# A change to a kernel

A Trainium2 kernel in raw Bass. Each change is traced through the code before it is run; then its result is given, and at the end why.

## The inputs

The reference program's inputs, by name, type and shape:

~~~text
x: float32 [2, 1024, 256]
cond_1024: float32 [2, 256]
L0_attn_Wq: float32 [256, 256]
L0_attn_Wk: float32 [256, 256]
L0_attn_Wv: float32 [256, 256]
L0_attn_conv_q: float32 [256, 4]
L0_attn_conv_k: float32 [256, 4]
L0_attn_conv_v: float32 [256, 4]
L0_attn_Wb: float32 [256, 4]
L0_attn_fir_s: float32 [256, 3]
L0_attn_fir_m: float32 [256, 15]
L0_attn_fir_l: float32 [256, 64]
L0_attn_gW1: float32 [5376, 512]
L0_attn_gb1: float32 [512]
L0_attn_gW2: float32 [512, 20]
L0_attn_gb2: float32 [20]
L0_attn_log_tau: float32 [4]
L0_attn_eps_logit: float32 [4, 5]
L0_attn_norm_w: float32 [64]
L0_attn_Wo: float32 [256, 256]
L0_cond2_W: float32 [256, 512]
L0_cond2_b: float32 [256]
L0_cond2_alpha: float32 [256]
L0_ffn_gate_w: float32 [8, 256]
L0_ffn_gate_b: float32 [8]
L0_ffn_w1: float32 [8, 1024, 256]
L0_ffn_b1: float32 [8, 1024]
L0_ffn_w2: float32 [8, 256, 1024]
L0_ffn_b2: float32 [8, 256]
~~~

## The kernel

This version passes the check below. Parts that the changes do not touch are left out, as marked.

~~~python
from collections import namedtuple
from contextlib import ExitStack
import numpy as np
import concourse.bass as bass
from concourse import mybir
F32 = mybir.dt.float32
ALU = mybir.AluOpType
ACT = mybir.ActivationFunctionType
AX = mybir.AxisListType
P = 128
B, T, D = 2, 1024, 256
C = D // P
J = C * B
H, DV = 4, 64
NP = 5
NS = 4
SUB = 4
# ... lines 18 to 22 left out
CH = 64
CHUNKS = T // CH
HF = 512
E, EH = 8, 1024
N = 512
# ... lines 28 to 30 left out
EARLY = 3
# ... lines 32 to 34 left out
def load_and_spike(nc, d, m):
# ... lines 36 to 38 left out
    UNITS = PARTS * J
    RING = J
    HALF = float(1.5 * 2 ** 23)
    I16 = mybir.dt.int16
    with ExitStack() as own:
        sb = lambda n, s, t=F32: own.enter_context(nc.sbuf_tensor("spike_" + n, s, t))
        sem = lambda n: m.early.enter_context(nc.semaphore("spike_" + n))
# ... lines 46 to 66 left out
        CHUNKS = W_TILES // W_CHUNK
# ... lines 68 to 76 left out
        w_in = [sem(f"gate_w_in{i}") for i in range(2)]
# ... lines 78 to 102 left out
        def _(act):
            act.wait_ge(edge_set, 2 * RING + 3)
            act.wait_ge(x_in, 5 * 16)
            def slope(u):
                if u >= 2:
                    act.wait_ge(summed, u - 1)
                nc.scalar.activation(rate4[u % 2][:], x_of(u), ACT.Relu, scale=float(SUB * DT)).then_inc(rated4, 1)
# ... lines 110 to 116 left out
            def first_count(u):
# ... lines 118 to 121 left out
                nc.scalar.activation(count[i][:, 2:].rearrange("p (t s) -> p s t", s=SUB), line[u % 2][:], ACT.Relu,
                                     bias=mid[:]).then_inc(rounded, 1)
# ... lines 124 to 159 left out
        def _(pe):
            pe.wait_ge(x_in, 5 * 16)
            for ch in range(CHUNKS):
                pe.wait_ge(w_in[ch % 2], 16 * (ch // 2 + 1))
                for i in range(W_CHUNK):
                    pair, a = divmod(ch * W_CHUNK + i, NS // 2)
                    at = P - 64 * a - pair
# ... lines 167 to 172 left out
        def _(dve):
# ... lines 174 to 177 left out
            def lines(u):
# ... lines 179 to 184 left out
                nc.vector.tensor_scalar(rate1[i][:], x_of(u), 0.0, DT, ALU.max, ALU.mult).then_inc(rated, 1)
# ... lines 186 to 238 left out
            with dve.If(wrong > 0):
                nc.vector.tensor_copy(v, v0[:]).then_inc(exact, 1)
                with dve.Fori(0, T) as t:
                    for k in range(SUB):
                        at = t * (6 * SUB + 1) + (6 * k + 1)
                        dve.wait_ge(exact, at)
                        nc.vector.scalar_tensor_tensor(u, m.xT[:, :, bass.ds(t, 1)].rearrange("p j o -> p (j o)"),
                                                       0.0, v, ALU.max, ALU.bypass).then_inc(exact, 1)
                        dve.wait_ge(exact, at + 1)
                        nc.vector.scalar_tensor_tensor(u, u, DT, v, ALU.mult, ALU.add).then_inc(exact, 1)
                        dve.wait_ge(exact, at + 2)
                        nc.vector.tensor_scalar(n, u, HALF, HALF, ALU.add, ALU.subtract).then_inc(exact, 1)
                        dve.wait_ge(exact, at + 3)
                        nc.vector.tensor_tensor(more, n, u, ALU.is_gt).then_inc(exact, 1)
                        dve.wait_ge(exact, at + 4)
                        nc.vector.tensor_tensor(s, n, more, ALU.subtract).then_inc(exact, 1)
                        dve.wait_ge(exact, at + 5)
                        nc.vector.tensor_tensor(v, u, s, ALU.subtract).then_inc(exact, 1)
                    nc.vector.tensor_scalar(m.hs[:, :, bass.ds(t, 1)].rearrange("p j o -> p (j o)"), s, PER_DT, None,
                                            ALU.mult).then_inc(exact, 1)
            dve.wait_ge(joined, 4)
def project(nc, d, m):
    with ExitStack() as own:
        sb = lambda n, s: own.enter_context(nc.sbuf_tensor("proj_" + n, s, F32))
        sem = lambda n: m.middle.enter_context(nc.semaphore("proj_" + n))
# ... lines 264 to 285 left out
        UNITS = [(i, j) for i in range(3) for j in range(J)]
# ... lines 287 to 293 left out
        def _(sp):
            for x in m.done_with:
                sp.sem_clear(x)
            for i, (a, cw) in enumerate(((d.Wq, d.conv_q), (d.Wk, d.conv_k), (d.Wv, d.conv_v))):
                sp.dma_start(w[:, i], a.rearrange("(c p) n -> p c n", p=P)).then_inc(w_in, 16)
                sp.dma_start(wc[:, i], cw.rearrange("(c p) n -> p c n", p=P)).then_inc(w_in, 16)
            sp.dma_start(wb4[:], d.Wb.rearrange("(c p) n -> p c n", p=P)).then_inc(w_in, 16)
            sp.dma_start(pick[:], d.c_pick).then_inc(w_in, 16)
            sp.dma_start(spread, d.c_spread).then_inc(w_in, 16)
        @block.tensor
        def _(pe):
            pe.wait_ge(w_in, 9 * 16)
# ... lines 306 to 341 left out
        def _(act):
# ... lines 343 to 351 left out
            for u in range(len(UNITS)):
# ... lines 353 to 358 left out
                if u == LAG + NORMED:
                    act.wait_ge(sum_ready, NORMED)
                    nc.scalar.activation(nrm[:], ps[0:ROWS, :], ACT.Sqrt, bias=m.eps6[0:ROWS, :]).then_inc(root_ready, 1)
# ... lines 362 to 364 left out
            for e in range(2):
                for half in range(2):
                    to = m.beta[e * DV:(e + 1) * DV].rearrange("p (i h) (c b) -> p i h c b", h=2, b=B)
                    nc.scalar.activation(to[:, :, half], by_head[half * DV:(half + 1) * DV, :, :, :, e],
                                         ACT.Sigmoid).then_inc(beta_ready, 1)
# ... lines 370 to 372 left out
        def _(dve):
            dve.wait_ge(w_in, 9 * 16)
            dve.wait_ge(padded, 1)
            for u, (i, j) in enumerate(UNITS):
# ... lines 377 to 381 left out
                nc.vector.tensor_scalar(out, pre[:, u % 2, 0:T], wc[:, i, c, 0:1], None, ALU.mult).then_inc(conv_step, 1)
                for k in range(1, KQ):
                    dve.wait_ge(conv_step, (KQ - 1) * u + k)
                    nc.vector.scalar_tensor_tensor(out, pre[:, u % 2, k:k + T], wc[:, i, c, k:k + 1], out,
                                                   ALU.mult, ALU.add).then_inc(conv_step if k < KQ - 1 else conv_ready, 1)
# ... lines 387 to 389 left out
            for g in range(GROUPS):
# ... lines 391 to 394 left out
                nc.vector.tensor_tensor(x, x, pb[g % 2][:], ALU.mult).then_inc(unit_ready, 1)
            dve.wait_ge(unit_ready, GROUPS)
def fir(nc, d, m):
# ... lines 398 to 403 left out
    RING = 3
    S_TAPS = FIR[0]
    with ExitStack() as own:
        sb = lambda n, s: own.enter_context(nc.sbuf_tensor("fir_" + n, s, F32))
        sem = lambda n: m.middle.enter_context(nc.semaphore("fir_" + n))
# ... lines 409 to 413 left out
        v_bank, y_bank, z_bank, s_bank = (
            [own.enter_context(nc.psum_tensor(f"fir_{n}_bank{i}", [P, N], F32)) for i in range(2)] for n in "vyzs")
# ... lines 416 to 440 left out
        def _(pool):
# ... lines 442 to 444 left out
            pool.wait_ge(short_ready, J)
# ... lines 446 to 451 left out
        def _(pe):
            for i in range(V_BANKS):
                if i >= 2:
                    pe.wait_ge(vt_ready, i - 1)
                for w in range(2 * i, 2 * i + 2):
                    b, t0 = w // CHUNKS, w % CHUNKS * CH
                    for c in range(C):
                        at = w % 2 * D + c * P
# ... lines 460 to 473 left out
            def turned(n):
# ... lines 475 to 481 left out
            def short_turned(i):
                pe.wait_ge(short_ready, J)
                if i >= 2:
                    pe.wait_ge(s_ready, i - 1)
                for a in range(2 * i, 2 * i + 2):
                    b, t0 = divmod(a * P, T)
                    for c in range(C):
                        at = a % 2 * D + c * P
# ... lines 490 to 499 left out
        def _(act):
# ... lines 501 to 504 left out
            def short_out(i):
                act.wait_ge(s_psum, i + 1)
                nc.scalar.copy(m.path[:, 2 * i:2 * i + 2, 0, :],
                               s_bank[i % 2][:].rearrange("p (a v) -> p a v", v=D)).then_inc(s_ready, 1)
# ... lines 509 to 517 left out
        def _(dve):
            dve.wait_ge(taps_in, 16)
            for j in range(J):
                out = short[:, j, :]
                nc.vector.tensor_scalar(out, m.v[:, j, FPAD - S_TAPS + 1:FPAD - S_TAPS + 1 + T], taps[:, j // B, 0:1], None,
                                        ALU.mult).then_inc(short_step, 1)
            for k in range(1, S_TAPS):
                off = FPAD - S_TAPS + 1 + k
                for j in range(J):
                    out = short[:, j, :]
                    dve.wait_ge(short_step, (k - 1) * J + j + 1)
                    nc.vector.scalar_tensor_tensor(out, m.v[:, j, off:off + T], taps[:, j // B, k:k + 1], out, ALU.mult,
                                                   ALU.add).then_inc(short_step if k < S_TAPS - 1 else short_ready, 1)
            dve.wait_ge(short_ready, J)
# ... lines 532 to 540 left out
def attend(nc, d, m):
    g = m.mix
    PH = NP * H
    HALF = CHUNKS // 2
    CJ = HALF * J
    BLK = CH // 2
    PER = N // BLK
    with ExitStack() as own:
        sb = lambda n, s: own.enter_context(nc.sbuf_tensor("delta_" + n, s, F32))
        sem = lambda n: m.whole.enter_context(nc.semaphore("delta_" + n))
# ... lines 551 to 560 left out
        turned = sb("turned", [P, CJ, BLK])
# ... lines 562 to 564 left out
        loc, kt, rest, us, state = ([sb(f"{n}{i}", [P, J, CH]) for i in range(2)]
                                    for n in ("loc", "kt", "rest", "us", "state"))
        bank = lambda n: own.enter_context(nc.psum_tensor("delta_" + n, [P, N], F32))
# ... lines 568 to 580 left out
        MIDS = CJ * BLK // N
# ... lines 582 to 586 left out
        def _(sp):
# ... lines 588 to 593 left out
            sp.dma_start(g.w1h[:], d.gW1[0:D, :].rearrange("(c p) n -> p c n", p=P)).then_inc(g.w1h_in, 16)
# ... lines 595 to 597 left out
        def _(pool):
# ... lines 599 to 605 left out
            for h in range(2):
                pool.wait_ge(turned_ready, h + 1)
                for x in range(2):
                    nc.gpsimd.tensor_copy(tt[blk(1, x), h * CJ:(h + 1) * CJ, x * BLK:(x + 1) * BLK],
                                          turned[blk(1, x)]).then_inc(tt_ready, 1)
        @block.tensor
        def _(pe):
# ... lines 613 to 631 left out
            def mids(h):
# ... lines 633 to 636 left out
                for g in range(MIDS):
                    for x in range(CJ // MIDS):
                        cj = g * CJ // MIDS + x
                        for e in range(2):
                            last = nc.tensor.matmul(p_bank[g][blk(e, 1), x * BLK:(x + 1) * BLK], off[h][blk(e, 0), cj, :],
                                                    top[blk(e, 0), cj, :], start=(x == 0), stop=True,
                                                    skip_group_check=True)
                    last.then_inc(mid_psum, 1)
            def lows(h):
                pe.wait_ge(turned_ready, h + 1)
                for g in range(MIDS):
                    pe.wait_ge(mid_ready, 2 * (h * MIDS + g) + 2)
                    for x in range(CJ // MIDS):
                        cj = g * CJ // MIDS + x
                        for e in range(2):
                            last = nc.tensor.matmul(p_bank[g][blk(e, 0), x * BLK:(x + 1) * BLK], mid[blk(e, 1), cj, :],
                                                    turned[blk(e, 1), cj, :], start=(x == 0), stop=True,
                                                    skip_group_check=True)
# ... lines 655 to 681 left out
            def change(n):
# ... lines 683 to 726 left out
        def _(act):
# ... lines 728 to 744 left out
            def low_out(h):
                for g in range(MIDS):
                    act.wait_ge(low_psum, h * MIDS + g + 1)
                    for e in range(2):
                        at = h * CJ + g * CJ // MIDS
                        nc.scalar.copy(tt[blk(e, 0), at:at + CJ // MIDS, BLK:],
                                       p_bank[g][blk(e, 0), :].rearrange("p (x i) -> p x i", i=BLK)).then_inc(low_ready, 1)
            def tt_out(h):
# ... lines 753 to 755 left out
                for x in range(2):
                    nc.scalar.copy(tt[blk(0, x), h * CJ:(h + 1) * CJ, x * BLK:(x + 1) * BLK],
                                   turned[blk(0, x)]).then_inc(tt_ready, 1)
# ... lines 759 to 773 left out
            nc.scalar.activation(tmp[:, 2, 0:H], tmp[:, 1, 0:H], ACT.Ln, bias=m.ones[:, 0:1]).then_inc(g.soft_exp, 1)
            nc.scalar.activation(tmp[:, 3, :], raw_in[:, 1, :], ACT.Sigmoid).then_inc(g.soft_exp, 1)
# ... lines 776 to 779 left out
            for n in range(CHUNKS):
                i, half = divmod(n, 2)
                act.wait_ge(r_psum, n + 1)
                nc.scalar.copy(rest[n % 2][:], r_bank).then_inc(rest_ready, 1)
# ... lines 784 to 787 left out
                if n < CHUNKS - 1:
                    act.wait_ge(s_psum, n + 1)
                    nc.scalar.copy(state[(n + 1) % 2][:], s_bank).then_inc(state_ready, 1)
# ... lines 791 to 803 left out
        def _(dve):
            dve.wait_ge(upto_in, 16)
            GROW = 2 * (BLK - 1)
            def fetch(h):
# ... lines 808 to 820 left out
                nc.vector.tensor_tensor(below[:], below[:], beta[:].unsqueeze(2).broadcast_to([P, BLK, BLK]),
                                        ALU.mult).then_inc(scaled, 1)
                dve.wait_ge(scaled, h + 1)
                dve.wait_ge(set_, 2 * h + 2)
            def grow(h, q):
# ... lines 826 to 829 left out
                nc.vector.tensor_tensor(more, below[:, q + 1:, q].unsqueeze(2).broadcast_to([P, left, w]),
                                        inv[:, q, 0:w].unsqueeze(1).broadcast_to([P, left, w]), ALU.mult).then_inc(grown_ready, 1)
                dve.wait_ge(grown_ready, h * (BLK - 1) + q + 1)
                nc.vector.tensor_tensor(inv[:, q + 1:, 0:w], inv[:, q + 1:, 0:w], more, ALU.subtract).then_inc(inv_ready, 1)
            def send(h):
                dve.wait_ge(inv_ready, (h + 1) * (BLK - 1))
                nc.vector.tensor_tensor(inv[:], inv[:], beta[:].unsqueeze(1).broadcast_to([P, BLK, BLK]),
                                        ALU.mult).then_inc(inv_scaled, 1)
# ... lines 838 to 844 left out
                nc.vector.transpose(turned[:].rearrange("p n r -> p r n"), inv[:]).then_inc(turned_ready, 1)
            def local(n):
                dve.wait_ge(l_psum, n + 1)
                nc.vector.tensor_tensor(loc[n % 2][:], l_bank, upto[:].unsqueeze(1).broadcast_to([P, J, CH]),
                                        ALU.mult).then_inc(loc_ready, 1)
            def sums(a):
                at = lambda x: g.st[:, a, x:x + EARLY * H]
# ... lines 852 to 855 left out
                nc.vector.tensor_reduce(at(32), by_head(sq[:, a % 2]), AX.X, ALU.add).then_inc(g.sums, 1)
            def temperature():
                tau = raw_in[:, 0, 0:H]
                dve.wait_ge(g.small_in, 32)
                nc.vector.tensor_scalar(tmp[:, 1, 0:H], tau, -1.0, None, ALU.mult).then_inc(g.small, 1)
                dve.wait_ge(g.small, 1)
                nc.vector.tensor_tensor(tmp[:, 0, 0:H], tmp[:, 1, 0:H], tau, ALU.max).then_inc(g.small, 1)
            def mix_constants():
# ... lines 864 to 867 left out
                nc.vector.tensor_scalar(g.eps[:], tmp[:, 3, :], 0.2, None, ALU.mult).then_inc(g.small, 1)
# ... lines 869 to 873 left out
                nc.vector.tensor_scalar(tmp[:, 2, 0:H], tmp[:, 1, 0:H], -1.0, 1.0, ALU.mult, ALU.add).then_inc(g.small, 1)
# ... lines 875 to 877 left out
                nc.vector.tensor_scalar(m.w1s[0:96, :], m.w1s[0:96, :], 1.0 / DV, None, ALU.mult).then_inc(g.w1s_scaled, 1)
# ... lines 879 to 903 left out
def mix_room(nc, m, life):
    g = Shared()
    PH = NP * H
    sb = lambda n, s: life.enter_context(nc.sbuf_tensor("mix_" + n, s, F32))
    sem = lambda n: m.whole.enter_context(nc.semaphore("mix_" + n))
# ... lines 909 to 916 left out
def mix(nc, d, m):
    TILES = N // P
    CHUNKS = B * T // N
    PH = NP * H
    g = m.mix
    with ExitStack() as own:
        sb = lambda n, s: own.enter_context(nc.sbuf_tensor("mix_" + n, s, F32))
        sem = lambda n: m.whole.enter_context(nc.semaphore("mix_" + n))
        sq = sb("path_sq", [P, 2, NP, D])
# ... lines 926 to 928 left out
        wo = sb("wo", [P, C, D])
# ... lines 930 to 934 left out
        o = sb("o", [P, TILES, D])
        o2 = sb("o2", [P, TILES, D])
# ... lines 937 to 939 left out
        bank = lambda n: own.enter_context(nc.psum_tensor(n, [P, N], F32))
        st_bank = bank("st_bank")
        lg_bank = bank("lg_bank")
        hid_bank = [bank(f"hid_bank{i}") for i in range(2)]
        ot_bank = [bank(f"ot_bank{i}") for i in range(2)]
        wo_bank = [bank(f"wo_bank{i}") for i in range(C)]
        names = ("g_in", "wo_scaled", "x_in", "sq_ready", "sq_sums", "norm_ready", "st_psum", "st_ready", "hid_psum", "gelu_ready",
                 "lg_psum", "soft", "shifted", "exp_ready", "probs_ready", "weighted", "adding", "mixed", "squared",
# ... lines 948 to 955 left out
        def _(sp):
# ... lines 957 to 963 left out
            for c in range(C):
                sp.dma_start(m.xT[:, c * B:(c + 1) * B, :], d.xT[c * P:(c + 1) * P]).then_inc(s.x_in, 16)
            sp.wait_ge(s.x_in, 16 * C)
        @block.gpsimd
        def _(pool):
            for a in range(CHUNKS * TILES):
# ... lines 970 to 973 left out
                nc.gpsimd.tensor_tensor(x, x, w, ALU.mult).then_inc(s.weighted, 1)
        @block.scalar
        def _(act):
# ... lines 977 to 987 left out
            def expo(n):
                act.wait_ge(s.shifted, 2 * n + 1)
                nc.scalar.activation(lg[:], lg[:], ACT.Exp).then_inc(s.exp_ready, 1)
            def norm(n):
                act.wait_ge(s.sq_sums, TILES * (n + 1))
                st = g.st[:, n * TILES:(n + 1) * TILES]
                nc.scalar.activation(st[:, :, 96:96 + PH], st[:, :, 32:32 + PH], ACT.Sqrt,
                                     bias=m.tiny[:]).then_inc(s.norm_ready, 1)
            def root(n):
# ... lines 997 to 999 left out
                nc.scalar.activation(rs[:], ms[:], ACT.Sqrt, bias=m.eps5[:], scale=1.0 / DV).then_inc(s.root_ready, 1)
            def turned_back(a):
                act.wait_ge(s.ot_psum, a + 1)
                k = a % TILES
                nc.scalar.copy(o_t[:, :, k * P:(k + 1) * P],
                               ot_bank[k % 2][:, 0:D].rearrange("p (c t) -> p c t", c=C)).then_inc(s.ot_ready, 1)
# ... lines 1006 to 1026 left out
        def _(pe):
            def hidden(n):
                b, t0 = where(n)
                pe.wait_ge(s.norm_ready, n + 1)
                for k in range(TILES):
                    last = nc.tensor.transpose(st_bank[:, k * P:(k + 1) * P], g.st[:, n * TILES + k, :], m.eye[:])
                last.then_inc(s.st_psum, 1)
                for f in range(HF // P):
                    if n or f >= 2:
                        pe.wait_ge(s.gelu_ready, 4 * n + f - 1)
                    for c in range(C):
                        nc.tensor.matmul(hid_bank[f % 2][:], g.w1h[:, c, f * P:(f + 1) * P],
                                         m.hs[:, c * B + b, t0:t0 + N], start=(c == 0), stop=False)
# ... lines 1040 to 1052 left out
            def turn_back(a):
# ... lines 1054 to 1057 left out
                for c in range(C):
                    last = nc.tensor.transpose(ot_bank[k % 2][:, c * P:(c + 1) * P], o[:, k, c * P:(c + 1) * P],
                                               m.eye[:])
# ... lines 1061 to 1081 left out
        def _(dve):
            def sums(a):
                now = late(a)
                at = lambda x: g.st[:, a, x:x + PH].rearrange("q (p h) -> q p h", h=H)[:, now.start:]
                x = path(a)[:, now.start:].rearrange("q p (h v) -> q p h v", v=DV)
                nc.vector.tensor_reduce(at(0), x, AX.X, ALU.add)
                nc.vector.tensor_reduce(at(64), x, AX.X, ALU.add, apply_absolute_value=True)
                dve.wait_ge(s.sq_ready, a + 1)
                nc.vector.tensor_reduce(at(32), sq[:, a % 2, now.start:].rearrange("q p (h v) -> q p h v", v=DV), AX.X,
                                        ALU.add).then_inc(s.sq_sums, 1)
            def scores(n):
# ... lines 1093 to 1099 left out
                nc.vector.tensor_tensor(rows(lg), rows(lg), each(g.itau), ALU.mult).then_inc(s.soft, 1)
# ... lines 1101 to 1103 left out
                nc.vector.tensor_tensor(flat, flat, top[:].unsqueeze(2).broadcast_to([P, TILES * H, NP]),
                                        ALU.subtract).then_inc(s.shifted, 1)
            def probs(n):
# ... lines 1107 to 1114 left out
                nc.vector.tensor_tensor(flat(lg), flat(lg), top[:].unsqueeze(2).broadcast_to([P, TILES * H, NP]),
                                        ALU.mult).then_inc(s.soft, 1)
                dve.wait_ge(s.soft, SOFT * n + 6)
                nc.vector.tensor_tensor(rows(lg), rows(lg), each(g.keep), ALU.mult).then_inc(s.shifted, 1)
                dve.wait_ge(s.shifted, 2 * n + 2)
# ... lines 1120 to 1135 left out
            def normed(n):
                dve.wait_ge(s.root_ready, n + 1)
                nc.vector.reciprocal(rs[:], rs[:]).then_inc(s.rs_ready, 1)
                dve.wait_ge(s.rs_ready, n + 1)
                x = o[:].rearrange("q t (h v) -> q (t h) v", v=DV)
                nc.vector.tensor_tensor(x, x, rs[:].unsqueeze(2).broadcast_to([P, TILES * H, DV]),
                                        ALU.mult).then_inc(s.on_ready, 1)
            def residual(n):
                b, t0 = where(n)
                dve.wait_ge(s.x_in, 16 * C)
                for c in range(C):
                    x = m.xT[:, c * B + b, t0:t0 + N]
                    dve.wait_ge(s.wo_psum, C * n + c + 1)
                    nc.vector.tensor_tensor(x, x, wo_bank[c][:], ALU.add).then_inc(s.z_ready, 1)
            for a in range(TILES):
                sums(a)
            dve.wait_ge(s.g_in, LOADS * 16)
            flat_wo = wo[:].rearrange("p c n -> p (c n)")
            nc.vector.tensor_scalar(flat_wo, flat_wo, nw[:], None, ALU.mult).then_inc(s.wo_scaled, 1)
            for i in range(CHUNKS + 1):
                if i + 1 < CHUNKS:
                    for k in range(TILES):
                        sums((i + 1) * TILES + k)
                if i:
                    for k in range(TILES):
                        combine((i - 1) * TILES + k)
                    squares(i - 1)
                    normed(i - 1)
                if i < CHUNKS:
                    scores(i)
                    probs(i)
                if i:
# ... lines 1168 to 1174 stand in the diff
    with ExitStack() as own:
        sb = lambda n, s: own.enter_context(nc.sbuf_tensor("recur_" + n, s, F32))
        sem = lambda n: m.whole.enter_context(nc.semaphore("recur_" + n))
        wg = sb("wg", [P, 2 * C, D])
        bias = sb("bias_g", [P, C])
        alpha = sb("alpha", [P, C])
        leak = sb("leak", [P, C])
# ... lines 1182 to 1191 stand in the diff
        one = sb("one_step", [P, 3, J])
        start = sb("h_start", [P, C, B])
        found_int = own.enter_context(nc.sbuf_tensor("found5_int", [1, 1], mybir.dt.int32))
        bank = [own.enter_context(nc.psum_tensor(f"r_bank{i}", [P, N], F32)) for i in range(8)]
        names = ("w_in", "ahead", "turned", "turned_out", "rows_out", "leaks", "zw_psum", "zw_ready", "h_ready", "a_psum", "g_ready", "gz_ready",
# ... lines 1197 to 1220 stand in the diff
            sp.dma_start(wg[:], d.wgT.rearrange("(k p) n -> p k n", p=P)).then_inc(s.w_in, 16)
            sp.dma_start(bias[:], d.bg).then_inc(s.w_in, 16)
            sp.dma_start(alpha[:], d.alpha).then_inc(s.w_in, 16)
            sp.dma_start(start[:], d.condT.rearrange("(c p) b -> p c b", p=P)).then_inc(s.w_in, 16)
# ... lines 1225 to 1231 stand in the diff
        W_IN = 16 * 4
        @block.tensor
        def _(pe):
            for i in range(UNITS):
                for a in range(2 * i, 2 * i + 2):
                    b, t0 = divmod(a * P, T)
                    for c in range(C):
                        at_c = a % 2 * D + c * P
                        last = nc.tensor.transpose(bank[i][:, at_c:at_c + P], m.xT[:, c * B + b, t0:t0 + P], m.eye[:])
                last.then_inc(s.turned, 1)
            pe.wait_ge(s.w_in, W_IN)
            for u in range(UNITS):
                b, t0, c = unit(u)
                pe.wait_ge(s.turned_out, u + 1)
                for k in range(C):
# ... lines 1247 to 1265 stand in the diff
            pe.wait_ge(s.verdict, 3)
            apart = pe.value_load(found_int[0:1, 0:1], min_val=0, max_val=1)
            with pe.If(apart > 0):
                with pe.Fori(0, T) as t:
                    pe.wait_ge(s.seq_h, t + 1)
                    for c in range(C):
                        for k in range(C):
                            last = nc.tensor.matmul(bank[0][:, c * B:(c + 1) * B], wg[:, k, c * P:(c + 1) * P],
                                                    m.h[:, k * B:(k + 1) * B, bass.ds(t, 1)].rearrange("p b o -> p (b o)"),
                                                    start=(c == 0 and k == 0), stop=(k == C - 1), skip_group_check=True)
                    last.then_inc(s.seq_psum, 1)
            pe.wait_ge(s.verdict, 3)
        @block.scalar
        def _(act):
            act.wait_ge(s.w_in, W_IN)
# ... lines 1281 to 1287 stand in the diff
                act.wait_ge(s.zw_psum, u + 1)
                nc.scalar.activation(zw[:, c * B + b, t0:t0 + N], bank[u][:], ACT.Identity,
                                     bias=bias[:, c:c + 1]).then_inc(s.zw_ready, 1)
# ... lines 1291 to 1306 stand in the diff
                nc.scalar.activation(out, out, ACT.Identity, bias=leak[:, c:c + 1],
                                     scale=leak_neg[:, c:c + 1]).then_inc(s.j_ready, 1)
            for u in range(ALL + LAG_F):
                if u < ALL:
# ... lines 1311 to 1317 stand in the diff
                with act.Fori(0, T) as t:
                    act.wait_ge(s.seq_a, t + 1)
                    nc.scalar.activation(one[:, 1, :], one[:, 0, :], ACT.Sigmoid).then_inc(s.seq_g, 1)
                    act.wait_ge(s.seq_u, 2 * t + 2)
                    nc.scalar.activation(m.h[:, :, bass.ds(t + 1, 1)].rearrange("p j o -> p (j o)"), one[:, 2, :],
                                         ACT.Tanh).then_inc(s.seq_h, 1)
# ... lines 1324 to 1337 stand in the diff
                if u >= LAG_ADD:
                    move(u - LAG_ADD)
        @block.vector
# ... lines 1341 to 1374 stand in the diff
                    argument(u)
                if u >= LAG_SCAN:
                    solve(u - LAG_SCAN)
            for r in range(UNITS):
                dve.wait_ge(s.res_ready, ALL - UNITS + r + 1)
                nc.vector.tensor_reduce(worst[:, r:r + 1], rest[:, r, :], AX.X, ALU.max,
                                        apply_absolute_value=True).then_inc(s.worst_ready, 1)
            dve.wait_ge(s.worst_ready, UNITS)
            nc.vector.tensor_scalar(fine[:], worst[:], TOL, None, ALU.is_le).then_inc(s.fine_ready, 1)
            dve.wait_ge(s.fine_psum, 1)
            nc.vector.tensor_reduce(found[:, 0:1], bank[0][:, 0:UNITS], AX.X, ALU.add).then_inc(s.verdict, 1)
            dve.wait_ge(s.verdict, 1)
            nc.vector.tensor_scalar(found[:, 1:2], found[:, 0:1], P * UNITS - 0.5, None, ALU.is_lt).then_inc(s.verdict, 1)
            dve.wait_ge(s.verdict, 2)
            nc.vector.tensor_copy(found_int[:], found[0:1, 1:2]).then_inc(s.verdict, 1)
            dve.wait_ge(s.verdict, 3)
            dve.wait_ge(s.h_ready, UNITS + ALL)
            apart = dve.value_load(found_int[0:1, 0:1], min_val=0, max_val=1)
            with dve.If(apart > 0):
                nc.vector.tensor_copy(one[:, 0, :], m.h[:, :, 0]).then_inc(s.seq_h, 1)
                at_t = lambda x, t: x[:, :, bass.ds(t, 1)].rearrange("p j o -> p (j o)")
                with dve.Fori(0, T) as t:
                    dve.wait_ge(s.seq_h, t + 1)
                    nc.vector.tensor_tensor(one[:, 2, :], at_t(m.h, t), leak_j[:], ALU.mult).then_inc(s.seq_hl, 1)
                    dve.wait_ge(s.seq_psum, t + 1)
                    nc.vector.tensor_tensor(one[:, 0, :], bank[0][:, 0:J], at_t(zw, t), ALU.add).then_inc(s.seq_a, 1)
                    dve.wait_ge(s.seq_g, t + 1)
                    nc.vector.tensor_tensor(one[:, 1, :], one[:, 1, :], at_t(m.xT, t), ALU.mult).then_inc(s.seq_u, 1)
                    dve.wait_ge(s.seq_u, 2 * t + 1)
                    dve.wait_ge(s.seq_hl, t + 1)
                    nc.vector.tensor_tensor(one[:, 2, :], one[:, 2, :], one[:, 1, :], ALU.add).then_inc(s.seq_u, 1)
            dve.wait_ge(s.verdict, 3)
def experts(nc, d, m, out):
# ... lines 1408 to 1410 left out
    with ExitStack() as own:
        sb = lambda n, s: own.enter_context(nc.sbuf_tensor("moe_" + n, s, F32))
        sem = lambda n: m.whole.enter_context(nc.semaphore("moe_" + n))
        I32 = mybir.dt.int32
        w2 = sb("w2", [P, E, K2, D])
        b1 = sb("b1", [P, E, K2])
        b2 = sb("b2", [P, E, D])
# ... lines 1418 to 1420 left out
        before = sb("before", [P, P])
# ... lines 1422 to 1433 left out
        first = sb("first", [P, E])
# ... lines 1435 to 1445 left out
        RING = 4
        row = sb("row", [P, RING, D])
        xin = [sb(f"xin{i}", [P, D]) for i in range(2)]
        zin = [sb(f"zin{i}", [P, D]) for i in range(2)]
# ... lines 1450 to 1452 left out
        y = [sb(f"y{i}", [P, D]) for i in range(2)]
        tr_bank = [own.enter_context(nc.psum_tensor(f"x_tr{i}", [P, N], F32)) for i in range(2)]
        hid_bank = [own.enter_context(nc.psum_tensor(f"x_hid{i}", [P, N], F32)) for i in range(2)]
        x_bank = own.enter_context(nc.psum_tensor("x_x", [P, D], F32))
        y_bank = own.enter_context(nc.psum_tensor("x_y", [P, D], F32))
        names = ("small_in", "w2_in", "b2_in", "cleared", "lg_psum", "r", "count_psum", "slots_ready", "slot_psum",
                 "tokens_ready", "eid_ready", "turned", "row_ready", "picked", "x_psum", "xt_ready", "hid_psum", "hid_ready",
# ... lines 1460 to 1468 left out
        def tokens(x, a, c):
            b, t0 = divmod(a * P, T)
            off = x.shape[2] - T
            return x[:, c * B + b, off + t0:off + t0 + P]
        @block.sync
        def _(sp):
            sp.dma_start(gw[:], d.gate_wT.rearrange("(c p) e -> p c e", p=P)).then_inc(s.small_in, 16)
            sp.dma_start(gb[:], d.gate_b.partition_broadcast(P)).then_inc(s.small_in, 16)
            for to, x in ((order, d.c_order), (before, d.c_before), (edges, d.c_edges), (ids, d.c_ids),
# ... lines 1478 to 1519 left out
        def _(pe):
# ... lines 1521 to 1526 left out
            def turn(a):
                if a >= 2:
                    pe.wait_ge(s.row_ready, a - 1)
                for c in range(C):
                    last = nc.tensor.transpose(tr_bank[a % 2][:, c * P:(c + 1) * P], tokens(m.h, a, c), m.eye[:])
                last.then_inc(s.turned, 1)
# ... lines 1533 to 1536 left out
            nc.tensor.matmul(hid_bank[0][:, 0:TILES * E], before[:], flat, start=True, stop=True)
# ... lines 1538 to 1548 left out
            def turn_in(g):
# ... lines 1550 to 1552 left out
                for c in range(C):
                    last = nc.tensor.transpose(x_bank[:, c * P:(c + 1) * P], xin[g % 2][:, c * P:(c + 1) * P], m.eye[:])
# ... lines 1555 to 1572 left out
            def turn_hidden(g):
                for n in range(2):
                    pe.wait_ge(s.hid_ready, g * 2 + (n + 1))
                    for k in range(K2 // 2):
                        kk = n * (K2 // 2) + k
                        last = nc.tensor.transpose(tr_bank[n][:, k * P:(k + 1) * P], hid[:, kk * P:(kk + 1) * P], m.eye[:])
# ... lines 1579 to 1594 left out
        def _(act):
            for a in range(TILES):
                act.wait_ge(s.turned, a + 1)
                if a >= RING:
                    act.wait_ge(row_out[a % RING], 16 * (a // RING))
                nc.scalar.copy(row[:, a % RING, :], tr_bank[a % 2][:, 0:D]).then_inc(s.row_ready, 1)
# ... lines 1601 to 1603 left out
            for g in range(BLOCKS):
# ... lines 1605 to 1607 left out
                for k in range(K2):
                    act.wait_ge(s.ht_psum, g * 2 + (k // (K2 // 2) + 1))
                    nc.scalar.activation(ht[:, k, :], tr_bank[k // (K2 // 2)][:, k % (K2 // 2) * P:(k % (K2 // 2) + 1) * P],
                                         ACT.Relu, bias=b1[:, bass.ds(e, 1), k]).then_inc(s.ht_ready, 1)
        @block.vector
        def _(dve):
# ... lines 1614 to 1624 left out
            nc.vector.tensor_tensor(lg[:], lg[:], wide(order), ALU.mult).then_inc(s.picked, 1)
# ... lines 1626 to 1642 left out
            nc.vector.memset(first[:, 0:1], 0.0).then_inc(s.r, 1)
            for e in range(E - 1):
                dve.wait_ge(s.r, n + 3 + e)
                nc.vector.tensor_tensor(first[:, e + 1:e + 2], first[:, e:e + 1], nblk[:, e:e + 1], ALU.add).then_inc(s.r, 1)
            n += E + 2
            dve.wait_ge(s.r, n)
            nc.vector.scalar_tensor_tensor(place[:], wide(first), float(P), cum[:, 0:TILES, :], ALU.mult,
# ... lines 1650 to 1654 left out
            nc.vector.tensor_tensor(place[:], place[:], hot[:], ALU.mult).then_inc(s.r, 1)
# ... lines 1656 to 1665 left out
            nc.vector.scalar_tensor_tensor(at_line[:], top[:], float(-P), slot[:], ALU.mult, ALU.add).then_inc(s.r, 1)
            nc.vector.tensor_tensor(in_block[:, :, 0, :], in_block[:, :, 1, :],
                                    token[:].unsqueeze(2).broadcast_to([P, TILES, BLOCKS]), ALU.mult).then_inc(s.slots_ready, 1)
# ... lines 1669 to 1673 left out
            nc.vector.tensor_tensor(upto[:], first[:].unsqueeze(1).broadcast_to([P, BLOCKS, E]),
# ... lines 1675 to 1682 left out
            nc.vector.tensor_scalar(empty[:], x_bank[:, BLOCKS:2 * BLOCKS], float(-2 * TOK), float(2 * TOK), ALU.mult,
# ... lines 1684 to 1719 left out
def constants():
    eye = np.eye(P, dtype=np.float32)
# ... lines 1722 to 1739 left out
def bands(taps):
    k = taps.shape[1]
    at = np.arange(P)[:, None] - CH - np.arange(CH)[None, :] + k - 1
    inside = (at >= 0) & (at < k)
    return np.where(inside, taps[:, np.clip(at, 0, k - 1)], np.float32(0)).transpose(1, 0, 2)
def layer_kernel(nc, ins, out):
    d = namedtuple("Inputs", ins)(**ins)
    with ExitStack() as ctx:
        def sb(name, shape, life=ctx):
            return life.enter_context(nc.sbuf_tensor(name, shape, F32))
# ... lines 1750 to 1753 left out
        m.eye = sb("eye", [P, P])
# ... lines 1755 to 1758 left out
        m.xT = sb("xT", [P, J, T])
        consts_in = ctx.enter_context(nc.semaphore("consts_in"))
        with ExitStack() as attn:
            m.w1s = sb("w1s", [P, HF], attn)
            m.hs = sb("hs", [P, J, T], attn)
            with nc.Block() as block:
                @block.sync
                def _(sp):
                    sp.dma_start(m.eye[:], d.c_eye).then_inc(consts_in, 16)
# ... lines 1768 to 1826 left out
~~~

## The check

Each version is built for the chip and then run in the instruction-level simulator with its race detector on. The run must end, and the outputs must be finite and agree with the reference within bounds. A version can fail by a data race, a semaphore race, a deadlock, NaN or inf, wrong values, a read of memory that it has not written, or a refusal by the build. The simulator fills memory that was never written with NaN and refuses most reads of bytes that still belong to an earlier tile.

## Change 1, to the kernel above

~~~diff
--- before.py
+++ after.py
@@ -1168,7 +1168,7 @@
                     residual(i - 1)
             dve.wait_ge(s.z_ready, C * CHUNKS)
 def recur(nc, d, m):
-    SWEEPS, TOL = 7, 1.6e-5
+    SWEEPS, SLOPES, TOL = 7, 4, 1.6e-5
     HALVES = T // N
     UNITS = B * HALVES * C
     ALL = SWEEPS * UNITS
@@ -1182,10 +1182,11 @@
         leak_neg = sb("leak_neg", [P, C])
         leak_j = sb("leak_j", [P, J])
         zw = sb("zw", [P, J, T])
-        other = sb("h_other", [P, J, 1 + T])
+        gate = sb("gate", [P, 4, N])
+        slopes = sb("slopes", [P, UNITS, N])
         step = sb("step", [P, UNITS, N])
         rest = sb("rest", [P, UNITS, N])
-        change = sb("change", [P, UNITS, N])
+        change = sb("change", [P, J, 1 + T])
         worst = sb("worst", [P, UNITS])
         fine = sb("fine", [P, UNITS])
         found = sb("found5", [P, 2])
@@ -1197,24 +1198,18 @@
                  "u_ready", "f_ready", "sq_ready", "j_ready", "res_ready", "change_ready", "worst_ready",
                  "fine_ready", "fine_psum", "verdict", "seq_h", "seq_psum", "seq_a", "seq_g", "seq_u", "seq_hl")
         s = namedtuple("RecurSemaphores", names)(*(sem(n) for n in names))
-        state = (other, m.h)
         RING = 4
-        a_bank = bank[:RING]
-        j_bank = bank[RING:]
         LAG_F, LAG_R, LAG_SCAN, LAG_ADD = 1, 1, 2, 3
         def unit(u):
             bn, c = divmod(u % UNITS, C)
             b, n = divmod(bn, HALVES)
             return b, n * N, c
-        def before(u):
+        def shifted(x, u, k=None):
             b, t0, c = unit(u)
-            return state[u // UNITS % 2][:, c * B + b, t0:t0 + N]
-        def at(u):
+            return x[:, (c if k is None else k) * B + b, t0:t0 + N]
+        def at(x, u):
             b, t0, c = unit(u)
-            return state[u // UNITS % 2][:, c * B + b, 1 + t0:1 + t0 + N]
-        def after(u):
-            b, t0, c = unit(u)
-            return state[(u // UNITS + 1) % 2][:, c * B + b, 1 + t0:1 + t0 + N]
+            return x[:, c * B + b, 1 + t0:1 + t0 + N]
         block = own.enter_context(nc.Block())
         @block.sync
         def _(sp):
@@ -1225,7 +1220,7 @@
             for i in range(UNITS):
                 sp.wait_ge(s.turned_out, i + 1)
                 sp.dma_start(m.z_rows[2 * i * P:2 * (i + 1) * P, :].rearrange("(a p) n -> p a n", p=P),
-                             change[:, i, :].rearrange("p (a n) -> p a n", n=D)).then_inc(s.rows_out, 16)
+                             rest[:, i, :].rearrange("p (a n) -> p a n", n=D)).then_inc(s.rows_out, 16)
             for e in range(E):
                 sp.dma_start(m.w1[:, e], d.w1T[e].rearrange("(c p) n -> p c n", p=P)).then_inc(s.ahead, 16)
             sp.wait_ge(s.ahead, 16 * E)
@@ -1247,19 +1242,19 @@
                     last = nc.tensor.matmul(bank[u][:], wg[:, C + k, c * P:(c + 1) * P], m.xT[:, k * B + b, t0:t0 + N],
                                             start=(k == 0), stop=(k == C - 1))
                 last.then_inc(s.zw_psum, 1)
-            pe.wait_ge(s.zw_ready, UNITS)
             pe.wait_ge(s.leaks, 5)
             for u in range(ALL):
-                b, t0, c = unit(u)
-                out = a_bank[u % RING][:]
-                if u >= RING:
-                    pe.wait_ge(s.f_ready, u - RING + 1)
-                nc.tensor.matmul(out, m.eye[:], zw[:, c * B + b, t0:t0 + N], start=True, stop=False)
-                pe.wait_ge(s.h_ready, u - u % C + C)
+                c = u % C
+                if u < UNITS:
+                    pe.wait_ge(s.zw_ready, u + 1)
+                    pe.wait_ge(s.h_ready, u - c + C)
+                else:
+                    pe.wait_ge(s.g_ready, u - UNITS + 1)
+                    pe.wait_ge(s.change_ready, u - UNITS - c + C)
+                x = m.h if u < UNITS else change
                 for k in range(C):
-                    last = nc.tensor.matmul(out, wg[:, k, c * P:(c + 1) * P],
-                                            state[u // UNITS % 2][:, k * B + b, t0:t0 + N], start=False,
-                                            stop=(k == C - 1))
+                    last = nc.tensor.matmul(bank[u % UNITS][:], wg[:, k, c * P:(c + 1) * P], shifted(x, u, k), start=False,
+                                            stop=(k == C - 1), skip_group_check=True)
                 last.then_inc(s.a_psum, 1)
             pe.wait_ge(s.fine_ready, 1)
             nc.tensor.matmul(bank[0][:, 0:UNITS], m.ones[:], fine[:], start=True, stop=True).then_inc(s.fine_psum, 1)
@@ -1281,7 +1276,7 @@
             for u in range(UNITS):
                 b, t0, c = unit(u)
                 j = c * B + b
-                nc.scalar.activation(state[0][:, j, 1 + t0:1 + t0 + N], m.xT[:, j, t0:t0 + N], ACT.Tanh,
+                nc.scalar.activation(m.h[:, j, 1 + t0:1 + t0 + N], m.xT[:, j, t0:t0 + N], ACT.Tanh,
                                      scale=0.5).then_inc(s.h_ready, 1)
             for u in range(UNITS):
                 b, t0, c = unit(u)
@@ -1291,16 +1286,20 @@
             act.wait_ge(s.leaks, 2)
             act.wait_ge(s.zw_ready, UNITS)
             def sigmoid(u):
+                c = u % C
                 act.wait_ge(s.a_psum, u + 1)
-                nc.scalar.activation(a_bank[u % RING][:], a_bank[u % RING][:], ACT.Sigmoid).then_inc(s.g_ready, 1)
+                nc.scalar.activation(gate[:, u % RING, :], bank[u % UNITS][:], ACT.Sigmoid,
+                                     bias=bias[:, c:c + 1]).then_inc(s.g_ready, 1)
             def value(u):
                 act.wait_ge(s.u_ready, u + 1)
-                nc.scalar.activation(step[:, u % UNITS, :], a_bank[u % RING][:], ACT.Tanh).then_inc(s.f_ready, 1)
+                if u >= UNITS:
+                    act.wait_ge(s.res_ready, u - UNITS + 1)
+                nc.scalar.activation(step[:, u % UNITS, :], gate[:, u % RING, :], ACT.Tanh).then_inc(s.f_ready, 1)
             def slope(u):
                 c = u % C
-                out = j_bank[u % RING][:]
-                if u >= RING:
-                    act.wait_ge(s.change_ready, u - RING + 1)
+                out = slopes[:, u % UNITS, :]
+                if u >= UNITS:
+                    act.wait_ge(s.change_ready, u - UNITS + 1)
                 act.wait_ge(s.f_ready, u + 1)
                 nc.scalar.activation(out, step[:, u % UNITS, :], ACT.Square).then_inc(s.sq_ready, 1)
                 act.wait_ge(s.sq_ready, u + 1)
@@ -1311,7 +1310,8 @@
                     sigmoid(u)
                 if u >= LAG_F:
                     value(u - LAG_F)
-                    slope(u - LAG_F)
+                    if u - LAG_F < SLOPES * UNITS:
+                        slope(u - LAG_F)
             act.wait_ge(s.verdict, 3)
             apart = act.value_load(found_int[0:1, 0:1], min_val=0, max_val=1)
             with act.If(apart > 0):
@@ -1324,14 +1324,18 @@
             act.wait_ge(s.verdict, 3)
         @block.gpsimd
         def _(pool):
+            nc.gpsimd.memset(change[:, :, 0], 0.0).then_inc(s.leaks, 1)
             pool.wait_ge(s.h_ready, UNITS)
+            pool.wait_ge(s.rows_out, 16 * UNITS)
             def residual(u):
                 pool.wait_ge(s.f_ready, u + 1)
-                nc.gpsimd.tensor_tensor(rest[:, u % UNITS, :], step[:, u % UNITS, :], at(u),
+                if u >= UNITS:
+                    pool.wait_ge(s.h_ready, u + 1)
+                nc.gpsimd.tensor_tensor(rest[:, u % UNITS, :], step[:, u % UNITS, :], at(m.h, u),
                                         ALU.subtract).then_inc(s.res_ready, 1)
             def move(u):
                 pool.wait_ge(s.change_ready, u + 1)
-                nc.gpsimd.tensor_tensor(after(u), at(u), change[:, u % UNITS, :], ALU.add).then_inc(s.h_ready, 1)
+                nc.gpsimd.tensor_tensor(at(m.h, u), at(m.h, u), at(change, u), ALU.add).then_inc(s.h_ready, 1)
             for u in range(ALL + LAG_ADD):
                 if LAG_R <= u < ALL + LAG_R:
                     residual(u - LAG_R)
@@ -1341,34 +1345,36 @@
         def _(dve):
             for i in range(UNITS):
                 dve.wait_ge(s.turned, i + 1)
-                nc.vector.tensor_copy(change[:, i, :], bank[i][:]).then_inc(s.turned_out, 1)
+                nc.vector.tensor_copy(rest[:, i, :], bank[i][:]).then_inc(s.turned_out, 1)
             dve.wait_ge(s.w_in, W_IN)
             nc.vector.tensor_scalar(leak[:], alpha[:], -1.0, 1.0, ALU.mult, ALU.add).then_inc(s.leaks, 1)
             dve.wait_ge(s.leaks, 1)
             nc.vector.tensor_scalar(leak_neg[:], leak[:], -1.0, None, ALU.mult).then_inc(s.leaks, 1)
             nc.vector.tensor_copy(leak_j[:].rearrange("p (c b) -> p c b", b=B),
                                   leak[:].unsqueeze(2).broadcast_to([P, C, B])).then_inc(s.leaks, 1)
-            for x in state:
-                nc.vector.tensor_copy(x[:, :, 0], start[:].rearrange("p c b -> p (c b)")).then_inc(s.leaks, 1)
+            nc.vector.tensor_copy(m.h[:, :, 0], start[:].rearrange("p c b -> p (c b)")).then_inc(s.leaks, 1)
             dve.wait_ge(s.leaks, 5)
             dve.wait_ge(s.h_ready, UNITS)
-            dve.wait_ge(s.rows_out, 16 * UNITS)
             def argument(u):
                 b, t0, c = unit(u)
-                x = a_bank[u % RING][:]
+                x = gate[:, u % RING, :]
                 dve.wait_ge(s.g_ready, u + 1)
                 nc.vector.tensor_tensor(x, x, m.xT[:, c * B + b, t0:t0 + N], ALU.mult).then_inc(s.gz_ready, 1)
                 dve.wait_ge(s.gz_ready, u + 1)
-                nc.vector.scalar_tensor_tensor(x, before(u), leak[:, c:c + 1], x, ALU.mult, ALU.add).then_inc(s.u_ready, 1)
+                if u >= UNITS:
+                    dve.wait_ge(s.h_ready, u + 1)
+                nc.vector.scalar_tensor_tensor(x, shifted(m.h, u), leak[:, c:c + 1], x, ALU.mult, ALU.add).then_inc(s.u_ready, 1)
             def solve(u):
                 b, t0, c = unit(u)
                 r = u % UNITS
-                first = 0.0 if t0 == 0 else change[:, r - C, N - 1:N]
-                dve.wait_ge(s.j_ready, u + 1)
+                first = 0.0 if t0 == 0 else change[:, c * B + b, t0:t0 + 1]
+                if u < SLOPES * UNITS:
+                    dve.wait_ge(s.j_ready, u + 1)
                 dve.wait_ge(s.res_ready, u + 1)
                 if t0:
                     dve.wait_ge(s.change_ready, u - C + 1)
-                nc.vector.tensor_tensor_scan(change[:, r, :], j_bank[u % RING][:], rest[:, r, :], first,
+                dve.wait_ge(s.a_psum, min(u - c + (C if t0 else 2 * C), ALL))
+                nc.vector.tensor_tensor_scan(at(change, u), slopes[:, r, :], rest[:, r, :], first,
                                              ALU.mult, ALU.add).then_inc(s.change_ready, 1)
             for u in range(ALL + LAG_SCAN):
                 if u < ALL:
~~~

### Trace

**Step 1. Hunks in order.**
- `SLOPES = 4` is added.
- `other` goes. `gate` [P,4,N] and `slopes` [P,UNITS,N] arrive, and `change` becomes [P,J,1+T].
- `state`, `a_bank`, `j_bank`, `before` and `after` go. `shifted(x,u,k)` and a new `at(x,u)` arrive.
- The sync DMA for `z_rows` reads `rest` instead of `change`.
- PE keeps the sum in `bank[u % UNITS]`. It adds wg·m.h in sweep 0 and wg·change later.
- ACT's starting tanh writes `m.h`. Sigmoid goes bank → `gate` with a bias, and slope writes `slopes` only for u < 32.
- Pool gains a memset of `change[:, :, 0]` that increments `s.leaks`, and a wait on `rows_out`. `move` updates `m.h` in place.
- DVE stages rows through `rest`. It makes one column-0 copy instead of two, loses the `rows_out` wait, and scans into `at(change, u)`.

Constants: UNITS = 2·2·2 = 8, ALL = 56, C = 2.

**Step 2. Space.** Per partition, `other` gives back 4·1025·4 = 16400 bytes. `gate` takes 4·512·4 = 8192, `slopes` takes 16384, and `change` grows from 16384 to 16400. The net growth is 8192 bytes. The whole total cannot be formed from the printed lines, so no finding comes from it.

**Step 3. Accumulation in the banks.** Does wg·change really add to the old sum? `bank[u]` is begun by the zw group with `start=(k == 0)`, and all later matmuls of the sweeps have `start=False` over the same 512 columns. The written bits therefore stay set, and the Trainium skill says a matmul without the first flag adds where they are set. Each unit has its own bank, so no other group clears its bits during the sweeps. The bias left out of the PSUM sum returns as `bias=bias[:, c:c + 1]` in the sigmoid.

Bank access: u = 0 waits `zw_ready` ≥ 1 after ACT's read of bank 0. u = 8 waits `g_ready` ≥ 1 after the sigmoid's read, and u = 55 waits for 48. PE and ACT are kept apart.

**Step 4. PE against `change`, and deadlock.** PE at u = 8 waits `change_ready` ≥ 8-8-0+2 = 2. It reads shifted columns 0..511, including the memset column 0. For the second half, u = 10 waits for 4 and its column 512 comes from units 0 and 1.

Can solve(8) overwrite these too early? It waits `a_psum` ≥ 8-0+4 = 12, that is, units 8 to 11, the readers of both halves. For u = 10 the wait is 12 as well. At u = 52, `min(52+4, 56)` is 56, but 52 has t0 = 0 and its readers are 52..55, so the count fits. u = 55 gives 56.

Could this wait block for ever? PE's unit 11 needs `g_ready` ≥ 4 and `change_ready` ≥ 4, both from the sweep before. No cycle appears.

**Step 5. `m.h` updated in place.** argument(u) for u ≥ 8 waits `h_ready` ≥ u+1: 8 starting tanhs plus moves 0..u-8. For u = 8 that is move 0, which wrote columns 1..512; shifted reads 0..511.

Does move(0) harm argument(2), which reads column 512? The DVE loop issues argument(2) before solve(0). VectorE's queue is strict FIFO, and the skill says an unheld VectorE instruction may start before its predecessor has finished. However, argument(2)'s second instruction starts only after the wait on `gz_ready`, and solve(0)'s scan over 512 elements follows. The increment that move needs comes after that whole scan, so a one-column overlap would require the earlier 512-element instruction to finish later than its successor.

PE's sweep-0 reads of `m.h` are covered by `a_psum` ≥ 4 before solve(0), hence before move(0).

**Step 6. Rings.** `step[r]`: value(8) waits `res_ready` ≥ 1, so the residual has read it. `rest[r]`: residual(8) waits `h_ready` ≥ 9, which follows move 0 and thus solve 0. `slopes[r]`: slope(8) waits `change_ready` ≥ 1. After u = 32 the slopes of sweep 3 are reused, and slope(24..31) is ordered before by solve's earlier `j_ready` waits up to 32.

`gate[u%4]`: sigmoid(4) follows value(0) on ACT's FIFO. It is a write after a read on one queue, and past SLOPES no wait on `f_ready` stands between them on ACT. This is a possible weak point, not a proven fault.

**Step 7. Row staging.** DVE writes `rest[:, i]` and the DMA reads it after `turned_out`. The first overwriter is residual(0) on Pool, which waits `rows_out` ≥ 128, all eight DMAs. Moving the wait to Pool therefore matches the moved buffer.

**Step 8. `s.leaks`.** The waits are `dve.wait_ge(s.leaks, 1)` and `act.wait_ge(s.leaks, 2)`, with 5 on PE and DVE. Who increments? Before: leak, leak_neg, leak_j and two column copies, all DVE, making 5. Now: leak, leak_neg, leak_j and one copy on DVE, making 4, plus Pool's `memset(change[:, :, 0], 0.0).then_inc(s.leaks, 1)`, making 5. The total of 5 still means everything is done, so PE's use of column 0 is ordered.

The low counts differ. Is anything before the memset on Pool? It is the first line of Pool's block, with no wait before it. DVE meanwhile goes through eight `turned` waits and `w_in` before it writes `leak`. So the memset can bring `leaks` to 1 long before `leak` is written. Then:

- DVE issues `tensor_scalar(leak[:], alpha[:], ...)`.
- `dve.wait_ge(s.leaks, 1)` passes on Pool's increment.
- `tensor_scalar(leak_neg[:], leak[:], ...)` reads `leak`, which may not have landed.

Does queue order close it? The skill warns that a read after a write between consecutive DVE instructions can see stale data without a semaphore. No other wait stands between the two. The `leak_j` copy reads `leak` under the same wait.

**Step 9. The wait for 2 on ACT.** It meant leak and leak_neg; now memset plus leak meet it. The use in slope(0) comes after `f_ready` ≥ 1, hence `u_ready` ≥ 1, hence DVE past its `leaks` ≥ 5, so the data read there is ordered after all. The wait itself can still be met by different increments. Step 8's wait has no such second guard.

**Step 10. Operands and remaining names.** Pool touches `change`, `step`, `rest` and `m.h`, all SBUF, never PSUM. The scan now takes both inputs and its start from SBUF: `change[:, j, t0:t0+1]` is column 512, written by unit u-C and waited for with `change_ready`. The fallback still uses `zw`, which ACT writes. The verdict matmul into bank 0 comes after `fine_ready`, following all sweeps.

**Step 11. Weighing.** The recurrence rewrite traces cleanly. The shared `s.leaks` does not: two unordered engines increment it while a wait for 1 means one particular increment. This holds on every schedule as a structural fault, and on the likely one Pool comes first. The forecast is a semaphore race at `dve.wait_ge(s.leaks, 1)`. The alternative name for the same fault is a data race on `leak`, and the `gate` reuse ranks behind it.

Verdict before the run: it fails with a semaphore race (chance of passing: 5 in 100).

### Result

The version failed with a semaphore race.

~~~text
SemaphoreRace: DVE (I-6206) waits for semaphore $225 recur_leaks >= 1, which can be met by Pool (I-5910) (incremented it to 1) and also by DVE (I-6204) (incremented it to 2): on hardware the wait may pass after either.
~~~

## Trying a fix

Step 8 found it: `dve.wait_ge(s.leaks, 1)` (I-6206) counts the `leak` write (I-6204), but Pool's unwaited `memset(change[:, :, 0], 0.0)` (I-5910) can supply the 1 on $225. Ordering the memset after DVE's four increments mends this wait and step 9's wait for 2.

~~~diff
--- before.py
+++ after.py
@@ -1325,4 +1325,5 @@
         @block.gpsimd
         def _(pool):
+            pool.wait_ge(s.leaks, 4)
             nc.gpsimd.memset(change[:, :, 0], 0.0).then_inc(s.leaks, 1)
             pool.wait_ge(s.h_ready, UNITS)
~~~

Pool's increment can now only be the fifth, after the four from DVE, so the waits for 1 and 2 have one meaning each. DVE makes its four increments before its wait for 5, and none of them needs Pool, so no cycle arises. The total and the space stay as they are. The remaining risk is a fault hidden so far, chiefly the `gate` ring reuse past `SLOPES` or the in-place `m.h` update. Chance of passing: 85 in 100.

The patched version passed the check.

The run confirms that no wait on `s.leaks` is ambiguous in the simulator; the patched version was not run on a chip. The patch cures the fault and keeps the total of 5. It gives up the early memset, which now follows four DVE increments whose data it does not need. Another place to mend is the memset itself: issued by DVE after its four increments and before its wait for 5, it would need no wait on Pool. Issued by DVE ahead of the write of `leak`, it would supply the count of 1 itself.

## Why change 1 failed

The deciding rule comes from the message: a wait that different increments can meet may pass after either. Where all the increments are of 1, as here, an increment that the wait does not count is safe only when it is ordered after the wait or after the increments that the wait counts. Before the change all five increments came from DVE's own instructions, in program order, so a count of 1 named the write of `leak`.

A chip could be harmed (not run). The VectorE page of the Trainium skill measured stale values where one DVE instruction reads what the previous one wrote with no semaphore between them, and `leak_neg` is computed from `leak` by the very next DVE instruction. `leak_j` also reads `leak`, but the `leak_neg` instruction stands between, and the page says that one intervening DVE instruction removed the effect.

The trace in hindsight. The trace's forecast was right, and step 8 decided it by asking who makes each of the five increments and in what order.

Step 9 holds too: `act.wait_ge(s.leaks, 2)` could be met by different increments. That line stays in the patched version but is no longer ambiguous, since Pool's increment now comes after all four from DVE.

Step 6's doubt about `gate` reuse, and step 5's argument from instruction length about column 512 of `m.h`, concern lines that the patched version keeps. That version passed the check, which settles them for the simulator only. Step 2 left the space total open; the patched version was built with the same buffers.

To carry over. When an increment from another engine replaces one of a semaphore's counts, check every lower wait on that semaphore as well as the total: an unchanged sum of 5 can hide a wait for 1 that now accepts the wrong producer.
